# A change to a kernel

A Trainium2 kernel in Tile. Each change is traced through the code before it is run; then its result is given, and at the end why.

## The inputs

From the reference program:

~~~python
kernel_name = 'mk_recurrent_d1_jaxref_r2_9a3359'
_drawn_inputs = setup_inputs
def setup_inputs(seed: int=0):
    np.random.seed(seed)
    _w = jnp.asarray
    def _L0_attn_setup():
        import jax, jax.numpy as jnp
        import numpy as np
        D_MODEL = 512
        N_HEADS = 16
        D_K = D_MODEL // N_HEADS
        WINDOW = 256
        NEG_INF = -1e+30
        key = jax.random.key(seed)
        ks = jax.random.split(key, 9)
        d = D_MODEL
        scale = 0.02
        return {'x': jax.random.normal(ks[0], (1, 1024, d), dtype=jnp.float32), 'Wq': jax.random.normal(ks[1], (d, d), dtype=jnp.float32) * scale, 'bq': jax.random.normal(ks[2], (d,), dtype=jnp.float32) * scale, 'Wk': jax.random.normal(ks[3], (d, d), dtype=jnp.float32) * scale, 'bk': jax.random.normal(ks[4], (d,), dtype=jnp.float32) * scale, 'Wv': jax.random.normal(ks[5], (d, d), dtype=jnp.float32) * scale, 'bv': jax.random.normal(ks[6], (d,), dtype=jnp.float32) * scale, 'Wo': jax.random.normal(ks[7], (d, d), dtype=jnp.float32) * scale, 'bo': jax.random.normal(ks[8], (d,), dtype=jnp.float32) * scale}
    _L0_attn_in = _L0_attn_setup()
    def _L0_ffn_setup():
        import jax, jax.numpy as jnp
        import numpy as np
        MAX_VAL = 100.0
        key = jax.random.key(seed)
        k1, k2, k3 = jax.random.split(key, 3)
        B, S, D_IN, D_OUT = (4, 4096, 512, 512)
        x = jax.random.normal(k1, (B, S, D_IN), dtype=jnp.float32)
        weights = jax.random.normal(k2, (D_OUT, D_IN), dtype=jnp.float32)
        scale = jnp.ones((D_OUT,), dtype=jnp.float32)
        bias = jax.random.normal(k3, (D_OUT,), dtype=jnp.float32)
        return {'x': x, 'weights': weights, 'scale': scale, 'bias': bias}
    _L0_ffn_in = _L0_ffn_setup()
    _d = {'L0_attn_x': _L0_attn_in['x'], 'L0_attn_Wq': _L0_attn_in['Wq'], 'L0_attn_bq': _L0_attn_in['bq'], 'L0_attn_Wk': _L0_attn_in['Wk'], 'L0_attn_bk': _L0_attn_in['bk'], 'L0_attn_Wv': _L0_attn_in['Wv'], 'L0_attn_bv': _L0_attn_in['bv'], 'L0_attn_Wo': _L0_attn_in['Wo'], 'L0_attn_bo': _L0_attn_in['bo'], 'L0_ffn_weights': _L0_ffn_in['weights'], 'L0_ffn_scale': _L0_ffn_in['scale'], 'L0_ffn_bias': _L0_ffn_in['bias']}
    _x0 = _d['L0_attn_x']
    _d['L0_attn_x'] = jax.random.normal(jax.random.fold_in(jax.random.key(seed), 1), (8, 1024, 512), dtype=_x0.dtype)
    del _x0
    return _d
def setup_inputs(seed=0):
    import zlib
    import numpy as np
    out = dict(_drawn_inputs(seed))
    spreads = {'L0_ffn_scale': (1.0, 0.2)}
    factors = {'L0_attn_bq': 22.212, 'L0_attn_bk': 64.0, 'L0_ffn_bias': 3.253}
    for name, (base, spread) in spreads.items():
        noise = np.random.default_rng([zlib.crc32(name.encode()), seed]).standard_normal(out[name].shape)
        drawn = base * np.exp(spread * noise) if base else spread * noise
        out[name] = jnp.asarray(drawn.astype(out[name].dtype))
    for name, factor in factors.items():
        out[name] = (out[name] * factor).astype(out[name].dtype)
    return out
~~~

## The kernel

This version passes the check below. Parts that the changes do not touch are left out, as marked.

~~~python
import math
from contextlib import ExitStack
import concourse.bass as bass
import concourse.tile as tile
from concourse import mybir
from concourse.masks import make_identity
from concourse._compat import with_exitstack
F32 = mybir.dt.float32
F32R = mybir.dt.float32r
BF16 = mybir.dt.bfloat16
AF = mybir.ActivationFunctionType
ALU = mybir.AluOpType
AX = mybir.AxisListType
P = 128
B = 8
L = 1024
D = 512
H = 16
DK = D // H
WINDOW = 256
NT = L // P
NC = D // P
NH = P // DK
HALF = 512
# ... lines 25 to 57 left out
LAST = {1: 6, 0: 8}
TOTAL = {1: 0, 0: 7}
@with_exitstack
def tile_gated_window_attention(
    ctx: ExitStack,
    tc: tile.TileContext,
    x: bass.AP,
    wq: bass.AP,
    bq: bass.AP,
    wk: bass.AP,
    bk: bass.AP,
    wv: bass.AP,
    bv: bass.AP,
    wo: bass.AP,
    bo: bass.AP,
    fw: bass.AP,
    fscale: bass.AP,
    fbias: bass.AP,
    out: bass.AP,
):
    nc = tc.nc
    PSUM = bass.MemoryType.PSUM
    def pool(name, bufs, **kw):
        return ctx.enter_context(tc.tile_pool(name=name, bufs=bufs, **kw))
    const = pool("const", 1)
    xpool = pool("xpool", 5)
    xres = pool("xres", 3)
# ... lines 85 to 98 stand in the diff
    ctx.enter_context(tc.manual_schedule())
    def head_rows(h):
        return slice(h * DK, (h + 1) * DK)
    def bank(name, dtype=F32, n=512):
        return ps_t.tile([P, n], dtype, tag="bank", name=name)
    def temp(name):
        return tmp.tile([P, D], F32, tag="tmp", name=name)
# ... lines 106 to 108 left out
    def load_x(b, it):
        where, tag = (vpool, "v") if (b, it // 4) == (0, 1) else (xpool, "x")
        t = where.tile([P, D], F32, tag=tag, name=f"x_{b}_{it}")
        nc.sync.dma_start(t, tokens(x, b, it))
        xt[b, it] = t
    staged = {}
    def fetch_weight(name, src, tiles, queue):
        staged[name] = [t[:, o, :] for t in tiles for o in range(t.shape[1])]
        n = D // len(tiles)
        for i, t in enumerate(tiles):
            queue.dma_start(t, src[i * n : (i + 1) * n, :].rearrange("(o p) d -> p o d", p=P))
    def chunks(where, tag, name):
        t = where.tile([P, NC, D], F32, tag=tag, name=name)
        return [t[:, 0:2, :], t[:, 2:4, :]]
    for it in range(4):
        load_x(0, it)
    fetch_weight("wk", wk, chunks(probs, "p", "wk_st"), nc.scalar)
    bias_r = temp("bias_r")[0 : 3 * NC, 0:P]
    for i, src in enumerate((bq, bk, bv)):
        nc.scalar.dma_start(bias_r[i * NC : (i + 1) * NC, :], src.rearrange("(c p) -> c p", p=P))
    bias_c = const.tile([P, 3 * NC], F32, name="bias_c")
    bq_c, bk_c, bv_c = (bias_c[:, i * NC : (i + 1) * NC] for i in range(3))
    for it in range(4, NT):
        load_x(0, it)
    fetch_weight("wq", wq, chunks(probs, "p", "wq_st"), nc.sync)
    fetch_weight("wv", wv, chunks(total, "total1", "wv_st"), nc.sync)
    fetch_weight("fw", fw, chunks(total, "total0", "fw_st"), nc.sync)
    rows = {}
    for name, src in (("fscale", fscale), ("fbias", fbias), ("bo", bo)):
        t = const.tile([P, D], F32, name=f"{name}_r")
        nc.sync.dma_start(t, src.partition_broadcast(P))
# ... lines 140 to 146 stand in the diff
    identb = const.tile([P, P], BF16, name="identb")
    neg_half = const.tile([P, 4], F32, name="neg_half")
    nc.gpsimd.memset(neg_half, -0.5)
    ones = const.tile([P, DK], F32, name="ones")
    nc.gpsimd.memset(ones, 1.0)
    neg1 = const.tile([P, P], BF16, name="neg1")
    nc.gpsimd.memset(neg1, -1.0)
    after = const.tile([P, P], BF16, name="after")
    place_of = const.tile([P, P], BF16, name="place_of")
    stage = temp("stage")[:, 0:P]
    nc.gpsimd.memset(after, 0.0)
    nc.gpsimd.memset(stage, 0.0)
    for h in range(NH):
        own = after[h * MT : (h + 1) * MT, :].rearrange("r (m w) -> r m w", w=NW)
# ... lines 161 to 164 left out
    def more_constants():
        nc.vector.tensor_copy(identb, ident)
        for h in range(NH):
            own = slice(h * MT, (h + 1) * MT)
            nc.vector.tensor_copy(
                stage[own, :].rearrange("r (m w) -> r m w", w=NW),
                ident[own, own].unsqueeze(2).to_broadcast([MT, MT, NW]),
            )
        nc.vector.tensor_copy(place_of, stage)
    class Work:
        def __init__(
            self, cost, run, split=None, edge=False, late=False, ready=None, turn=False,
            opens=False, closes=False, slow=False,
        ):
            self.cost, self.run, self.split = cost, run, split
            self.edge, self.late, self.turn = edge or turn, late, turn
            self.opens, self.closes, self.slow = opens, closes, closes and slow
            self.ready = ready or (lambda: True)
            self.early = False
    wT = {}
    copies = [0]
    def evacuate(dst, src):
        copies[0] += 1
        if copies[0] % 2:
            nc.vector.tensor_copy(dst, src)
        else:
            nc.scalar.copy(dst, src)
# ... lines 192 to 200 stand in the diff
            else:
                ps = bank(f"{name}T_{c}")
            for o in range(NC):
                nc.tensor.transpose(
                    ps[:, o * P : (o + 1) * P], staged[name][o][:, c * P : (c + 1) * P], ident
                )
            if name == "fw":
                sg = temp(f"sign_{c}")
                nc.vector.tensor_scalar(sg, ps, 0.0, 2.0, ALU.is_ge, ALU.mult)
# ... lines 210 to 220 stand in the diff
        mv, rstd, shift_by = {}, {}, {}
        def stats(i, it):
            if i == 0:
                mv[0] = small.tile([P, 4, 2], F32, tag="mv", name=f"mv_{b}_{half}")
            st = small.tile([P, 6], F32, tag="st", name=f"st_{b}_{it}")
            nc.vector.bn_stats(st, xt[b, it])
            nc.vector.bn_aggr(mv[0][:, i, :], st)
        def scale(lo=0, hi=4):
            if lo == 0:
                rstd[0] = small.tile([P, 4], F32, tag="rstd", name=f"rstd_{b}_{half}")
            r = rstd[0][:, lo:hi]
            nc.gpsimd.tensor_scalar(r, mv[0][:, lo:hi, 1], EPS, None, ALU.add)
# ... lines 233 to 235 left out
            shift_by[0] = small.tile([P, 4], F32, tag="nmr", name=f"nmr_{b}_{half}")
            scaled.add((b, half))
            nc.gpsimd.tensor_tensor(shift_by[0], mv[0][:, :, 0], rstd[0], ALU.mult)
            nc.gpsimd.tensor_scalar(shift_by[0], shift_by[0], -1.0, None, ALU.mult)
        def normalise(i, it):
            x = xt[b, it]
            normed.add((b, it))
# ... lines 243 to 250 left out
        def turn(i, it):
            if (b, half) not in xnT:
                xnT[b, half] = seq.tile([P, NC, HALF], F32, tag="xnT", name=f"xnT_{b}_{half}")
            turned.add((b, it))
            ps = bank(f"xnT_ps_{b}_{it}")
            x = xt.pop((b, it))
            normed.discard((b, it))
            for c in range(NC):
                nc.tensor.transpose(ps[:, c * P : (c + 1) * P], x[:, c * P : (c + 1) * P], ident)
            nc.scalar.copy(
                xnT[b, half][:, :, i * P : (i + 1) * P], ps.rearrange("p (c t) -> p c t", c=NC)
            )
# ... lines 263 to 268 left out
    def xn_cols(b, it):
        return xnT[b, it // 4][:, :, (it % 4) * P : (it % 4 + 1) * P]
    vt, qt, kt, gd = {}, {}, {}, {}
    def product(name, pairs, cost, after, ready=None, slow=False):
        hold = []
        n = len(pairs)
        def chunk(i, lo=0, hi=512):
            if i == 0 and lo == 0:
                hold.append(bank(name))
            lhsT, rhs = pairs[i]()
            for q in range(NH):
                cols = head_rows(q)
                nc.tensor.matmul(
                    hold[0][cols, lo:hi], lhsT=lhsT[:, cols], rhs=rhs[:, lo:hi],
                    start=(i == 0 and lo == 0), stop=(i == n - 1), skip_group_check=True,
                )
            if i == n - 1 and hi == 512:
                after(hold[0])
        def work(i):
            def piece(lo, hi, split=None):
                return Work(
                    (hi - lo) / 512 * cost, lambda: chunk(i, lo, hi), split, ready=ready,
                    opens=i == 0 and lo == 0, closes=i == n - 1 and hi == 512, slow=slow,
                )
            def split(part):
                at = min(max(64 * math.ceil(part / cost * 8 - 0.3), 192), 320)
# ... lines 295 to 311 stand in the diff
            if (b, g) not in into:
                into[b, g] = qk.tile([P, L], F32, tag=which, name=f"{which}_{b}_{g}")
            nc.scalar.activation(
                into[b, g][:, half * HALF : (half + 1) * HALF], ps, AF.Identity,
                bias=bias[:, g : g + 1], scale=1.0,
            )
        return product(
            f"{which}_ps_{b}_{g}_{half}",
            [
                (lambda c=c: (wT[w][:, c, g * P : (g + 1) * P], xnT[b, half][:, c, :]))
                for c in range(NC)
            ],
            0.86,
# ... lines 325 to 336 stand in the diff
            y[0] = temp(f"y_{b}_{it}")
            nc.vector.tensor_tensor(ps, ps, rows["fscale"], ALU.mult)
            nc.vector.tensor_tensor(y[0], ps, rows["fbias"], ALU.add)
            nc.gpsimd.tensor_scalar(y[0], y[0], MAX_VAL, -MAX_VAL, ALU.min, ALU.max)
        def squash():
            t[0] = temp(f"t_{b}_{it}")
            nc.scalar.activation(t[0], y[0], AF.Tanh, scale=0.5)
        def finish():
            nc.vector.scalar_tensor_tensor(t[0], t[0], 1.0, y[0], ALU.add, ALU.mult)
            if b not in gd:
                gd[b] = spill.tile([NT, P, D], F32, tag="g", name=f"g_{b}")
            nc.sync.dma_start(gd[b][it], t[0])
        squash = Work(0, squash, ready=lambda: 0 in y)
        finish = Work(0, finish, ready=lambda: 0 in t)
        hold = []
        def passes(i):
            if i == 0:
                hold.append(bank(f"y_ps_{b}_{it}"))
            for c in range(NC):
                nc.tensor.matmul(
                    hold[0], lhsT=part[i][:, c, :], rhs=wT["fw"][:, c, :],
# ... lines 358 to 363 stand in the diff
            passes(1)
        if plain:
            main = product(
                f"y_ps_{b}_{it}",
                [(lambda c=c: (xn_cols(b, it)[:, c, :], wT["fw"].bitcast(F32)[:, c, :]))
                 for c in range(NC)],
                0.86,
                after,
                slow=True,
            )
            return None, main, squash, finish
        halves = [
            Work(1.0, lambda: passes(0), edge=True, ready=lambda: bool(part), opens=True),
            Work(1.0, lambda: passes(1), ready=lambda: bool(hold), closes=True, slow=True),
        ]
        main = Work(
# ... lines 380 to 386 stand in the diff
    pm = const.tile([P, 2, NT, NH], F32, name="pm")
    nc.gpsimd.memset(pm, LOWEST)
    shift = {}
    def quad(name):
        return ps_q.tile([P, NH, 512], F32, tag="quad", name=name)
    def maxima_quad(b, g, n):
        sc = quad(f"s_{b}_{g}_{n}")
        at, fresh = 0, False
        for i, lo, hi in S_QUADS[n]:
            w = hi - lo
            if lo <= i * P < hi:
                for h in range(NH):
                    nc.tensor.matmul(
                        sc[:, h, at + w - P : at + w],
                        lhsT=place_of[head_rows(h), :],
                        rhs=after[head_rows(h), :],
                        start=not fresh,
                        stop=False,
                        skip_group_check=True,
# ... lines 406 to 408 left out
        at = 0
        for i, lo, hi in S_QUADS[n]:
            w = hi - lo
            for h in range(NH):
                nc.tensor.matmul(
# ... lines 414 to 418 left out
                    skip_group_check=True,
# ... lines 420 to 422 left out
        at = 0
# ... lines 424 to 429 left out
    def shift_parts(half):
        its = slice(half * 4, half * 4 + 4)
        m = small.tile([P, 4, NH, 4], F32, tag="m", name="m", bufs=2)
        part = mt.rearrange("p i (h r) -> p i h r", h=NH)[:, its]
        both = pm.rearrange("p c i h -> p i h c")[:, its]
        def reduce(out, of, op=ALU.add, **kw):
# ... lines 436 to 444 left out
    def shift_rows(b, g, half):
        ps = bank(f"mT_ps_{b}_{g}_{half}", BF16)
# ... lines 447 to 452 left out
        at, segs = 0, []
# ... lines 454 to 458 left out
    def probs_quad(b, g, n):
        segs, width = segments(n)
        sc = quad(f"t_{b}_{g}_{n}")
        for k, (f, j, lo, w, at) in enumerate(segs):
            for h in range(NH):
                r = slice(h * DK, h * DK + 3)
                nc.tensor.matmul(
# ... lines 466 to 470 left out
                    skip_group_check=True,
                )
        for f, j, lo, w, at in segs:
            if j * P >= f * HALF:
                for h in range(NH):
                    nc.tensor.matmul(
# ... lines 477 to 481 left out
                        skip_group_check=True,
                    )
        for f, j, lo, w, at in segs:
            q0 = f * HALF + lo
            for h in range(NH):
                nc.tensor.matmul(
# ... lines 488 to 492 left out
                    skip_group_check=True,
# ... lines 494 to 502 left out
    aT = {}
    def attend_quad(b, g, n):
        segs, _ = segments(n)
        for k, (f, j, lo, w, at) in enumerate(segs):
# ... lines 507 to 509 left out
            for h in range(NH):
                nc.tensor.matmul(
# ... lines 512 to 516 left out
                    skip_group_check=True,
                )
    def add_probs(b, g, n):
        def add(f, m, lo, w, at):
            t, p = pts[b, g, TOTAL[f]], pts[b, g, m]
            n_at_once = max(HALF // w, 1)
            for h in range(0, NH, n_at_once):
                hs = slice(h, h + n_at_once)
                nc.gpsimd.tensor_tensor(
                    t[:, hs, lo : lo + w], t[:, hs, lo : lo + w], p[:, hs, at : at + w], ALU.add
                )
        for f, j, lo, w, at in segments(n)[0]:
            if n > TOTAL[f]:
                add(f, n, lo, w, at)
        for f in (0, 1):
            if n == TOTAL[f]:
                for early in range(FIRST[f], n):
                    for f2, j, lo, w, at in segments(early)[0]:
# ... lines 535 to 541 stand in the diff
        for h in range(NH):
            nc.tensor.matmul(
                ps[head_rows(h), :],
                lhsT=ones,
                rhs=pts[b, g, TOTAL[f]][:, h, :],
                start=True,
                stop=True,
                skip_group_check=True,
            )
        keep_sum(b, g, f, ps)
    sums = {}
    def sum_quad(b, g, n):
        segs, _ = segments(n)
        for k, (f, j, lo, w, at) in enumerate(segs):
            first = n == FIRST[f]
            last = n == LAST[f] and all(s[0] != f for s in segs[k + 1 :])
            if first:
                sums[f] = bank(f"sum_{b}_{g}_{f}")
            for h in range(NH):
                nc.tensor.matmul(
                    sums[f][head_rows(h), lo : lo + w],
# ... lines 563 to 566 left out
                    skip_group_check=True,
# ... lines 568 to 573 left out
    def normalise_heads(b, g, f, part=None):
        cols = slice(0, HALF) if part is None else slice(part * P, (part + 1) * P)
        nc.vector.tensor_tensor(
            aT[b, g, f][:, cols], av[b, g, f][:, cols], aT[b, g, f][:, cols], ALU.mult
        )
    back = {}
    def output_work(b, it):
        def fetch():
            g = xres.tile([P, D], F32, tag="io", name=f"gb_{b}_{it}")
            nc.sync.dma_start(g, gd[b][it])
            xr = xres.tile([P, D], F32, tag="io", name=f"xb_{b}_{it}")
            nc.sync.dma_start(xr, tokens(x, b, it))
            back[it] = g, xr
        def after(ps):
            gb, xr = back.pop(it)
            s = temp(f"s_{b}_{it}")
            nc.vector.tensor_tensor(ps, ps, rows["bo"], ALU.add)
            nc.vector.tensor_tensor(s, ps, gb, ALU.mult)
            nc.gpsimd.tensor_tensor(s, s, xr, ALU.add)
            nc.sync.dma_start(tokens(out, b, it), s)
        pairs = [
# ... lines 595 to 601 stand in the diff
        def ahead():
            nc.gpsimd.tensor_tensor(s, gb, rows["bo"], ALU.mult)
            nc.gpsimd.tensor_tensor(xr, xr, s, ALU.add)
        def rest():
            for part, queue in enumerate((nc.sync, nc.scalar)):
                at = slice(part * 256, part * 256 + 256)
                ps = bank(f"o_ps_{b}_{it}_{part}")
                for g in range(NC):
                    for h in range(NH):
                        cols = slice((it % 4) * P + h * DK, (it % 4) * P + (h + 1) * DK)
                        nc.tensor.matmul(
                            ps[head_rows(h), 0:256],
                            lhsT=aT[b, g, it // 4][:, cols],
                            rhs=wT["wo"][:, g, at],
                            start=(g == 0),
                            stop=(g == NC - 1),
                            skip_group_check=True,
                        )
                nc.vector.tensor_tensor(s[:, at], ps[:, 0:256], gb[:, at], ALU.mult)
                nc.vector.tensor_tensor(s[:, at], s[:, at], xr[:, at], ALU.add)
                queue.dma_start(tokens(out, b, it)[:, :, at], s[:, at])
        return ahead, rest
    def row_work():
        wide = []
        def spread():
            wide.append(temp("bvb").rearrange("p (c t) -> p c t", c=NC))
# ... lines 628 to 651 stand in the diff
    )
    class Block:
        def __init__(self, at, main):
            self.at, self.main, self.head, self.tail = at, main, [], []
            self.early = False
        def work(self):
            def free(fns):
                return [fn if isinstance(fn, Work) else Work(0, fn) for fn in fns]
            works = free(self.head) + self.main + free(self.tail)
            for w in works:
# ... lines 662 to 667 stand in the diff
        for word in text.split():
            kind, number = word[0], word.strip("'")[1:]
            bb = b + word.count("'")
            i = len(blocks)
            if kind == "|":
                for block in blocks:
                    block.early = block.early or block.at == (b, g)
                continue
            if kind == "N":
                half = int(number)
                stats, scale, normalise, turn = norm_work(b + 1, half)
                for k in range(4):
                    done = lambda key=(b + 1, 4 * half + k): key in normed
                    there = lambda key=(b + 1, 4 * half + k): key in xt
                    link(
                        i - 5 + (2 + k // 2 if half else 0) + k // 2,
                        Work(0, stats[k], late=True, ready=there),
                    )
                    by = lambda key=(b + 1, half): key in scaled
                    link(i + half + max(1, k), Work(0, normalise[k], ready=by))
                    link(i + half + 2 + k, Work(0.5, turn[k], turn=True, ready=done))
                link(i - 2 + 2 * half, Work(0, scale, late=True, ready=there))
                continue
            if kind == "-":
                main = []
# ... lines 693 to 704 stand in the diff
            else:
# ... lines 706 to 712 stand in the diff
    for b in range(B):
        for g in range(NC):
            n0 = len(blocks)
            plan(b, g, (OPENING if b == 0 else STEADY if b + 1 < B else CLOSING)[g])
            if b + 1 == B:
                continue
            if g == 0:
                for it in range(4):
                    link(n0 + 1 + it, lambda b=b, it=it: load_x(b + 1, it))
            elif g == 1:
                for k in range(4):
                    ready = lambda key=(b + 1, k - 1): key[1] < 0 or key in turned
                    fn = lambda b=b, it=4 + k: load_x(b + 1, it)
                    link(n0 + 5 + k, Work(0, fn, ready=ready), True)
    for i, fn, tail in links:
        block = blocks[min(max(i, 0), len(blocks) - 1)]
        if isinstance(fn, Work) and fn.cost:
            block.main.insert(len(block.main) - 1, fn)
        elif tail or i >= len(blocks):
            block.tail.append(fn)
        else:
            block.head.append(fn)
    def beside(b, g):
        return [work for block in blocks if block.at == (b, g) for work in block.work()]
    class Beside:
        def __init__(self, work, own):
            self.work = list(work)
            self.own = list(own)
# ... lines 741 to 743 left out
        def closes_slowly(self, want):
            for w in self.work:
                want -= w.cost
                if w.slow or want < 0:
                    return w.slow and want > -0.1
            return False
        def fill(self, want, kept=None, early=False, turns=1):
            spent, edge, put_off = 0.0, [], []
            since, slow, next_open = 9.0, False, False
            while self.work:
                w = self.work[0]
                if early and not w.early:
                    break
                free = w.cost == 0
                if not (free or w.turn or w.ready()):
                    while edge:
                        edge.pop(0).run()
                if not w.ready() or w.turn and turns < 1:
                    if not (free or w.turn):
                        break
                    turns = 0 if w.turn else turns
                    put_off.append(self.work.pop(0))
                    continue
                if w.late:
# ... lines 768 to 773 stand in the diff
                    else:
                        w.run()
                elif spent > want - (0.3 if w.cost == 1 else 0.1):
                    break
                elif w.split:
                    self.work[0:1] = w.split(want - spent)
                    for part in self.work[:2]:
                        part.early = w.early
                    continue
                elif w.edge:
                    edge.append(w)
                else:
# ... lines 786 to 791 stand in the diff
                turns -= w.turn
                spent += w.cost
                self.work.pop(0)
            again = []
            for w in edge:
                if w.turn and next_open and (slow or since < 0.8):
                    again.append(w)
                else:
                    w.run()
            self.work[0:0] = again + put_off
            if again:
                spent -= sum(w.cost for w in again)
# ... lines 804 to 809 stand in the diff
            old = (b, g) != (0, 0)
            own = [0.35, 0, 0.86 * old, 0, 0, 0, 0, 0.35, 0.86]
            sides[b, g] = Beside(beside(b, g), own)
        return sides[b, g]
    norms = [norm_work(0, half) for half in range(2)]
    warm = bank("warm")
    for _ in range(24):
        nc.tensor.transpose(warm[:, 0:P], ident, ident)
    for fn in turn_weight("wk"):
        fn()
    ps = bank("bias_ps")
    nc.tensor.transpose(ps[:, 0 : 3 * NC], bias_r, ident[0 : 3 * NC, 0 : 3 * NC])
    nc.scalar.copy(bias_c, ps[:, 0 : 3 * NC])
    stats, scale, normalise, turn = norms[0]
# ... lines 824 to 829 left out
    for k in range(4):
        turn[k]()
# ... lines 832 to 839 left out
    for fn in turn_weight("wq"):
        fn()
    for w in heads_work(0, 0, 0, "q"):
        w.run()
    for k in range(4):
        norms[1][2][k]()
        norms[1][3][k]()
    for w in heads_work(0, 0, 1, "q"):
        w.run()
# ... lines 849 to 862 stand in the diff
        if n == 6:
            shift_parts(1)
        if n == NQ - 1:
            shift_parts(0)
        start.fill(start.share())
        if n == 7:
            shift_rows(0, 0, 1)
    start.fill(1e9)
    steps = [(b, g, n) for b in range(B) for g in range(NC) for n in range(NQ)]
    for s, (b, g, n) in enumerate(steps):
        last = (b, g) == (B - 1, NC - 1)
        nxt = None if last else (b, g + 1) if g + 1 < NC else (b + 1, 0)
        old = None if (b, g) == (0, 0) else (b, g - 1) if g else (b - 1, NC - 1)
        turn = {0: (b, g, 0), 7: (*nxt, 1) if nxt else None}.get(n)
        add = {LAST[1] + 2: None if last else (b, g, 1), 2: (*old, 0) if old else None}.get(n)
        now, kept = side(b, g), []
        mine = now.own[0]
        share = now.share()
        line = [now, side(*nxt)] if nxt else [now]
        def fill(want, kept=None, turns=1):
            spent = 0.0
# ... lines 884 to 890 stand in the diff
        if s:
            attend_quad(*steps[s - 1])
            if last and n:
                sum_quad(*steps[s - 1])
            else:
                add_probs(*steps[s - 1])
        if add:
            sum_keys(*add)
            invert(*add, 0)
# ... lines 900 to 902 left out
        first = nxt is not None and turn and now.closes_slowly(1.2 - mine)
        if first:
            shift_rows(*turn)
# ... lines 906 to 910 left out
        if turn and not first:
# ... lines 912 to 918 left out
        if add:
            invert(*add, 1)
# ... lines 921 to 927 left out
                normalise_heads(*old, 0)
        if last and n == LAST[1] + 1:
            for part in range(4):
                invert(b, g, 1, part)
            normalise_heads(b, g, 1)
        for w in kept:
# ... lines 934 to 943 stand in the diff
                    w.early = True
                side(*nxt).work[0:0] = now.work
            continue
        for w in behind[:2]:
            w.run()
        del behind[:2]
    b, g = B - 1, NC - 1
# ... lines 951 to 955 left out
    for i, it in enumerate(order):
# ... lines 957 to 961 left out
        if it == order[-1]:
            rest()
            continue
# ... lines 965 to 984 left out
def kernel(**inputs):
# ... lines 986 to 992 left out
    for name in _INS:
        a = _np.ascontiguousarray(inputs[name])
        arrays[f"in_{name}_dram"] = a
        args.append(
            nc.dram_tensor(
# ... lines 998 to 1000 left out
    for i, (shape, dtype) in enumerate(_OUTS):
        dt = _mybir.dt.from_np(_np.dtype(dtype))
        args.append(nc.dram_tensor(f"out_{i}_dram", shape, dt, kind="ExternalOutput").ap())
# ... lines 1004 to 1008 left out
~~~

## The check

Each version is built for the chip and then run in the instruction-level simulator with its race detector on. The run must end, and the outputs must be finite and agree with the reference within bounds. A version can fail by a data race, a semaphore race, a deadlock, NaN or inf, wrong values, a read of memory that it has not written, or a refusal by the build. The simulator fills memory that was never written with NaN and refuses most reads of bytes that still belong to an earlier tile. Tile gives a tile its slot at its first write; tiles of one tag take their slots in the order in which the code first writes them, while other ready work may be reordered; a deadlock over slots is found when the kernel is built.

## Change 1, to the kernel above

~~~diff
--- before.py
+++ after.py
@@ -85,14 +85,18 @@
     seq = pool("seq", 2)
     vpool = pool("vpool", 12)
     qk = pool("qk", 3)
-    heads = pool("heads", 6)
+    heads = pool("heads", 5)
     probs = pool("probs", 2)
     total = pool("total", 1)
     tmp = pool("tmp", 5)
     parts = pool("parts", 1)
+    part_sums = pool("part_sums", 1)
+    sums_p = pool("sums", 1)
+    wvo = pool("wvo", 1)
     rows_p = pool("rows", 1)
     small = pool("small", 4)
     spill = pool("spill", 2, space=bass.MemoryType.DRAM)
+    kept_w = pool("kept_w", 1, space=bass.MemoryType.DRAM)
     ps_q = pool("ps_q", 1, space=PSUM)
     ps_a = pool("ps_a", 2, space=PSUM)
     ps_t = pool("ps_t", 2, space=PSUM)
@@ -140,7 +144,9 @@
         rows[name] = t
     fetch_weight(
         "wo", wo,
-        [heads.tile([P, 1, D], F32, tag="a0", name=f"wo_st_{o}") for o in range(NC)], nc.sync,
+        [
+            heads.tile([P, 1, D], F32, tag="a0", name=f"wo_st_{o}", bufs=6) for o in range(NC)
+        ], nc.sync,
     )
     ident = const.tile([P, P], F32, name="ident")
     make_identity(nc, ident)
@@ -192,9 +198,11 @@
     def turn_weight(name):
         def turn(c):
             if c == 0:
-                wT[name] = const.tile(
-                    [P, NC, D], F32R if name == "fw" else F32, name=f"{name}T"
-                )
+                if name == "wo":
+                    shared_tile(name)
+                else:
+                    dtype = F32R if name == "fw" else F32
+                    wT[name] = const.tile([P, NC, D], dtype, name=f"{name}T")
             dst = wT[name]
             if name == "wk" and c % 2:
                 ps = ps_a.tile([P, 512], F32, tag="av", name=f"wkT_{c}")
@@ -210,11 +218,55 @@
                 nc.vector.tensor_scalar(dst[:, c, :], sg, -1.0, None, ALU.add)
             elif name == "wo":
                 nc.scalar.mul(dst[:, c, :], ps, 0.5)
+                wb["turned"] = c
             elif name == "wk":
                 nc.scalar.copy(dst[:, c, :], ps)
             else:
                 evacuate(dst[:, c, :], ps)
         return [lambda c=c: turn(c) for c in range(NC)]
+    BLOCKS = ("A11", "A12", "A22", "S1", "S2", "S3", "S4")
+    wb, weight_d = {}, {}
+    def shared_tile(name):
+        wb["name"] = None
+        t = wvo.tile([P, len(BLOCKS) * D], F32, tag="w", name=f"{name}_shared")
+        if name == "wv":
+            wb["tile"] = t
+            for i, block in enumerate(BLOCKS):
+                wb[block] = t[:, i * D : (i + 1) * D].rearrange("p (c e) -> p c e", c=2)
+        else:
+            wb["tile"] = t[:, 0 : NC * D]
+            wT["wo"] = wb["tile"].rearrange("p (c e) -> p c e", c=NC)
+    def turn_blocks():
+        def turn(c):
+            if c == 0:
+                shared_tile("wv")
+                t = heads.tile([P, D], F32, tag="a1", name="a21", bufs=5)
+                wb["A21"] = t.rearrange("p (c e) -> p c e", c=NC // 2)
+            ps = bank(f"wvT_{c}")
+            for o in range(NC):
+                nc.tensor.transpose(
+                    ps[:, o * P : (o + 1) * P], staged["wv"][o][:, c * P : (c + 1) * P], ident
+                )
+            low, high = (("A11", "A21"), ("A12", "A22"))[c // 2]
+            nc.scalar.copy(wb[low][:, c % 2, :], ps[:, 0:256])
+            nc.vector.tensor_copy(wb[high][:, c % 2, :], ps[:, 256:512])
+        return [lambda c=c: turn(c) for c in range(NC)]
+    def sum_blocks():
+        for out, a, b, op in (
+            ("S1", "A21", "A22", ALU.add),
+            ("S3", "A11", "A21", ALU.subtract),
+            ("S2", "S1", "A11", ALU.subtract),
+            ("S4", "A12", "S2", ALU.subtract),
+        ):
+            nc.vector.tensor_tensor(wb[out], wb[a], wb[b], op)
+    def keep_weight(name):
+        weight_d[name] = kept_w.tile(list(wb["tile"].shape), F32, tag=name, name=f"{name}_d")
+        nc.sync.dma_start(weight_d[name], wb["tile"])
+        wb["name"] = name
+    def load_weight(name):
+        shared_tile(name)
+        nc.sync.dma_start(wb["tile"], weight_d[name])
+        wb["name"] = name
     xnT, scaled, normed, turned = {}, set(), set(), set()
     def norm_work(b, half):
         its = range(4 * half, 4 * half + 4)
@@ -295,17 +347,87 @@
                 return [piece(0, at), piece(at, 512)]
             return piece(0, 512, split)
         return [work(i) for i in range(n)]
-    def values_work(b, it):
-        def after(ps):
-            vt[b, it] = vpool.tile([P, D], F32, tag="v", name=f"v_{b}_{it}")
-            nc.scalar.copy(vt[b, it], ps)
-        return product(
-            f"v_ps_{b}_{it}",
-            [(lambda c=c: (xn_cols(b, it)[:, c, :], wT["wv"][:, c, :])) for c in range(NC)],
-            0.86,
-            after,
-            lambda: (b, it) in turned,
-        )
+    def plus(out, a, b):
+        nc.vector.tensor_tensor(out, a, b, ALU.add)
+    def plus_halves(out, ps):
+        nc.vector.tensor_reduce(out, ps.rearrange("p (n e) -> p e n", n=2), AX.X, ALU.add)
+    class Pair:
+        def __init__(self, name, x, there, close):
+            self.name, self.x, self.there = name, x, there
+            self.prepared = False
+            self.t, hold = {}, []
+            phases = (
+                (("X11", "A11"), ("T2", "S2")),
+                (("T3", "S3"), ("T1", "S1")),
+                (("T4", "A22"), ("X22", "S4")),
+                (("X21", "A12"),),
+            )
+            def matmul(k, part, c):
+                if part == 0 and c == 0:
+                    hold.append(bank(f"{name}_ps_{k}"))
+                lhs, rhs = phases[k][part]
+                for q in range(NH):
+                    cols = head_rows(q)
+                    nc.tensor.matmul(
+                        hold[k][cols, part * 256 : part * 256 + 256],
+                        lhsT=self.t[lhs][:, c, cols], rhs=wb[rhs][:, c, :],
+                        start=(part == 0 and c == 0), stop=(c == 1), skip_group_check=True,
+                    )
+                if part + 1 == len(phases[k]) and c == 1:
+                    close(k, hold[k])
+            ready = lambda: self.prepared and wb["name"] == "wv"
+            atoms = [
+                Work(
+                    0.43, lambda k=k, part=part, c=c: matmul(k, part, c), ready=ready,
+                    opens=part == 0 and c == 0, closes=part + 1 == len(parts_k) and c == 1,
+                    slow=True,
+                )
+                for k, parts_k in enumerate(phases)
+                for part in range(len(parts_k))
+                for c in range(2)
+            ]
+            self.halves = [atoms[:8], atoms[8:]]
+        def prepare(self):
+            t = self.t
+            t.update(self.x())
+            for i in range(1, 5):
+                t[f"T{i}"] = sums_p.tile([P, 2, P], F32, tag=f"t{i}", name=f"{self.name}_t{i}")
+            for out, a, b in (
+                ("T1", "X12", "X11"), ("T2", "X22", "T1"), ("T3", "X22", "X12"), ("T4", "X21", "T2"),
+            ):
+                nc.gpsimd.tensor_tensor(t[out], t[a], t[b], ALU.subtract)
+            self.prepared = True
+        def then_prepare(self, other):
+            self.halves[1].insert(2, Work(0, other.prepare, ready=other.there))
+    LO, HI = slice(0, 256), slice(256, 512)
+    def part_sum(name, i):
+        return part_sums.tile([P, 256], F32, tag=f"u{i}", name=f"{name}_u{i}")
+    def values_pair(b, i, j):
+        name = f"v_{b}_{i}"
+        u = {}
+        def x():
+            return {
+                f"X{d + 1}{n + 1}": xn_cols(b, it)[:, 2 * d : 2 * d + 2, :]
+                for d in range(2) for n, it in enumerate((i, j))
+            }
+        def close(k, ps):
+            if k == 0:
+                u[0], u[1] = part_sum(name, 0), part_sum(name, 1)
+                plus_halves(u[1], ps)
+                nc.scalar.copy(u[0], ps[:, LO])
+            elif k == 1:
+                for it in (i, j):
+                    vt[b, it] = vpool.tile([P, D], F32, tag="v", name=f"v_{b}_{it}")
+                u[2], u[3] = part_sum(name, 2), part_sum(name, 3)
+                plus(u[2], ps[:, LO], u[1])
+                plus(vt[b, j][:, HI], ps[:, HI], u[2])
+                plus(u[3], ps[:, HI], u[1])
+            elif k == 2:
+                plus(vt[b, i][:, HI], ps[:, LO], u[2])
+                plus(vt[b, j][:, LO], ps[:, HI], u[3])
+            else:
+                plus(vt[b, i][:, LO], ps[:, LO], u[0])
+        return Pair(name, x, lambda: (b, i) in turned and (b, j) in turned, close)
     def heads_work(b, g, half, which):
         w, bias, into = {"q": ("wq", bq_c, qt), "k": ("wk", bk_c, kt)}[which]
         def after(ps):
@@ -325,12 +447,14 @@
             after,
             lambda: all((b, half * 4 + i) in turned for i in range(4)),
         )
+    busy, gate_order = set(), []
     def gate_work(b, it, plain=False):
         part, y, t = {}, {}, {}
         def split():
+            busy.add(gate_order.pop(0))
             src = xn_cols(b, it)
             for i in range(2):
-                part[i] = parts.tile([P, NC, P], F32R, tag=f"x{i}", name=f"x{i}_{b}_{it}", bufs=2)
+                part[i] = parts.tile([P, NC, P], F32R, tag=f"x{i}", name=f"x{i}_{b}_{it}")
             nc.scalar.copy(part[0], src)
             nc.gpsimd.tensor_tensor(part[1], src, part[0].bitcast(F32), ALU.subtract)
         def after(ps):
@@ -358,6 +482,7 @@
                     start=(i == 0 and c == 0), stop=(i == 1 and c == NC - 1),
                 )
             if i:
+                busy.clear()
                 after(hold[0])
         def both():
             passes(0)
@@ -380,7 +505,10 @@
             2.0, both, lambda _: halves, edge=True, ready=lambda: bool(part),
             opens=True, closes=True, slow=True,
         )
-        split = Work(0, split, ready=lambda: (b, it) in turned)
+        gate_order.append((b, it))
+        split = Work(
+            0, split, ready=lambda: (b, it) in turned and not busy and gate_order[0] == (b, it)
+        )
         return split, [main], squash, finish
     mt = const.tile([P, NT, P], BF16, name="mt")
     nc.gpsimd.memset(mt, 0.0)
@@ -535,7 +663,9 @@
                         if f2 == f:
                             add(f, early, lo, w, at)
     def keep_sum(b, g, f, ps):
-        aT[b, g, f] = heads.tile([P, HALF], F32, tag=f"a{f}", name=f"aT_{b}_{g}_{f}")
+        aT[b, g, f] = heads.tile(
+            [P, HALF], F32, tag=f"a{f}", name=f"aT_{b}_{g}_{f}", bufs=5 if f else 6
+        )
         nc.scalar.copy(aT[b, g, f], ps)
     def sum_keys(b, g, f):
         ps = bank(f"sum_{b}_{g}_{f}")
@@ -595,7 +725,8 @@
             (lambda g=g: (aT[b, g, it // 4][:, (it % 4) * P : (it % 4 + 1) * P], wT["wo"][:, g, :]))
             for g in range(NC)
         ]
-        return fetch, product(f"o_ps_{b}_{it}", pairs, 0.86, after, lambda: it in back, True)
+        ready = lambda: it in back and wb["name"] == "wo"
+        return fetch, product(f"o_ps_{b}_{it}", pairs, 0.86, after, ready, True)
     def last_output(b, it):
         gb, xr = back.pop(it)
         s = temp(f"s_{b}_{it}")
@@ -628,24 +759,27 @@
             nc.vector.tensor_copy(wide[0], bv_c.unsqueeze(2).to_broadcast([P, NC, P]))
         def after(ps):
             nc.vector.scalar_tensor_tensor(rows["bo"], rows["bo"], 0.5, ps, ALU.mult, ALU.add)
-        return spread, product(
-            "bo_ps", [(lambda c=c: (wide[0][:, c, :], wT["wo"][:, c, :])) for c in range(NC)], 0.86, after,
-            lambda: bool(wide), True,
+        there = lambda: wb["turned"] == NC - 1
+        pairs = [(lambda c=c: (wide[0][:, c, :], wT["wo"][:, c, :])) for c in range(NC)]
+        return (
+            [Work(0, spread, ready=there)]
+            + product("bo_ps", pairs, 0.86, after, lambda: bool(wide), True)
+            + [Work(0, lambda: keep_weight("wo"), ready=there)]
         )
     STEADY = (
-        "V4 G2 V5 q20 | V7 G3 V6 k20 q21 G4 k21",
-        "O4 G5 O5 | q30 N0 k30 O6 q31 G6 k31 G7",
-        "N1 O7 O0 | O1 k00' V0' q00' O2 O3 q01'",
-        "k01' V1' | q11' G0' V2' k10' G1' V3' k11' q10'",
+        "V45 G2 | q20 V67 Lo G3 k20 q21 G4 k21",
+        "O4 O5 G5 O6 O7 | q30 N0 k30 q31 G6 k31 N1 G7",
+        "O0 O1 O2 O3 Lv | k00' q00' k01' q01'",
+        "V01' G0' | q11' V23' k10' G1' k11' q10'",
     )
     OPENING = (
-        "V2 G0 V3 V4 G1 V5 V7 V6 G2 k20 q21 k21",
-        "G3 q20 q30 N0 k30 | G4 q31 G5 k31 G6 V0'",
-        "G7 N1 V1' | k00' q00' W0 V2' W1 V3' W2 q01' W3",
-        "k01' G0' R | q11' k10' G1' k11' q10'",
+        "V23 G0 V45 | V67 G1 k20 G2 q21 k21",
+        "G3 W0 q20 W1 G4 | q30 W2 N0 k30 W3 R G5 q31 Lv N1 G6 k31",
+        "G7 V01' | k00' q00' k01' q01'",
+        "G0' V23' | q11' k10' G1' k11' q10'",
     )
     CLOSING = (
-        "V4 V5 | q20 V7 V6 k20 q21 k21",
+        "V45 V67 Lo | q20 k20 q21 k21",
         "O4 O5 | q30 k30 O6 q31 O7 k31",
         "H2 O0 H3 O1 H4 O2 H5 O3 H6 H7 |",
         "-",
@@ -662,6 +796,7 @@
                 w.early = self.early
             return works
     blocks, links = [], []
+    pairs = [values_pair(0, 0, 1)]
     def link(i, fn, tail=False):
         links.append((i, fn, tail))
     def plan(b, g, text):
@@ -693,12 +828,23 @@
             elif kind in "qk":
                 main = heads_work(bb, int(number[0]), int(number[1]), kind)
             elif kind == "V":
-                main = values_work(bb, int(number))
+                pair = values_pair(bb, *(int(n) for n in number))
+                pairs[-1].then_prepare(pair)
+                pairs.append(pair)
+                blocks.append(Block((b, g), pair.halves[0]))
+                main = pair.halves[1]
+            elif kind == "L":
+                blocks[-1].main.append(
+                    Work(
+                        0, lambda name=f"w{number}": load_weight(name),
+                        ready=lambda name=f"w{number}": name in weight_d,
+                    )
+                )
+                continue
             elif kind == "W":
                 main = [Work(0.5, turn_weight("wo")[int(number)], edge=True)]
             elif kind == "R":
-                spread, main = row_work()
-                link(i - 3, spread)
+                main = row_work()
             elif kind == "O":
                 fetch, main = output_work(b - 1, int(number))
                 link(i - 1, fetch)
@@ -706,7 +852,7 @@
                 split, main, squash, finish = gate_work(bb, int(number), kind == "H")
                 if split is not None:
                     link(i - 3, split)
-                later = 1 if b in (0, B - 1) else 0
+                later = 1 if b == 0 else 0
                 link(i + 2 + later, squash)
                 link(i + 3 + later, finish)
             blocks.append(Block((b, g), main))
@@ -768,6 +914,8 @@
                     behind.append(w)
                 elif free and kept is not None:
                     kept.append(w)
+                elif w.opens and shut["banks"] == 2:
+                    break
                 elif free or spent + w.cost <= want + 0.1:
                     if w.edge:
                         edge.append(w)
@@ -786,6 +934,9 @@
                     w.run()
                 if w.opens:
                     next_open = since < 9
+                    shut["banks"] = 2 * (shut["banks"] > 0)
+                if w.closes and w.slow and shut["beside"] and shut["banks"] == 0:
+                    shut["banks"] = 1
                 since += w.cost
                 if w.closes:
                     since, slow, next_open = 0.0, w.slow, False
@@ -804,6 +955,7 @@
                 spent += self.fill(want - spent, kept, early, 0)
             return spent
     behind = []
+    shut = {"beside": False, "banks": 0}
     sides = {}
     def side(b, g):
         if (b, g) not in sides:
@@ -849,14 +1001,14 @@
     def woven(works, turns):
         turns = [Work(0.5, fn) for fn in turns]
         return works[:2] + turns[:1] + works[2:] + turns[1:]
-    wv_turns, fw_turns = turn_weight("wv"), turn_weight("fw")
+    wv_turns, fw_turns = turn_blocks(), turn_weight("fw")
     start = heads_work(0, 0, 1, "k")
     start += woven(heads_work(0, 1, 1, "q"), wv_turns[:2])
     start += woven(heads_work(0, 1, 0, "k"), wv_turns[2:])
-    start += values_work(0, 0)
+    start += [Work(0, sum_blocks), Work(0, lambda: keep_weight("wv")), Work(0, pairs[0].prepare)]
     start += woven(heads_work(0, 1, 1, "k"), fw_turns[:2])
     start += woven(heads_work(0, 1, 0, "q"), fw_turns[2:])
-    start += values_work(0, 1)
+    start += pairs[0].halves[0] + pairs[0].halves[1]
     start = Beside(start, [0] * NQ)
     for n in range(NQ):
         maxima_quad(0, 0, n)
@@ -884,7 +1036,7 @@
             for one in line:
                 if spent < want - 0.1:
                     spent += one.fill(want - spent, kept, one is not now, turns)
-                if one.work:
+                if any(w.cost for w in one.work):
                     break
             return spent
         probs_quad(b, g, n)
@@ -934,10 +1086,12 @@
             w.run()
         spent = now.fill(1e9) if n == NQ - 1 else 0.0
         if nxt:
+            shut.update(beside=True, banks=0)
             want = max(share, 2.45 if len(S_QUADS[n]) > 1 else 2.35) - spent
             want -= fill(want)
             if want > 0.5:
                 want -= fill(want, turns=2)
+            shut.update(beside=False, banks=0)
         if n == NQ - 1:
             if nxt:
                 for w in now.work:
~~~

### Trace

1. Hunks in order.
   - Pools: `heads` default 6 to 5; new `part_sums`, `sums_p`, `wvo`, each with one buffer; a DRAM pool `kept_w`.
   - `wo_st` tiles keep `bufs=6` on tag a0.
   - `turn_weight`: "wo" now goes to a shared tile, and `wb["turned"]` is recorded.
   - New `shared_tile`, `turn_blocks`, `sum_blocks`, `keep_weight`, `load_weight`.
   - `values_work` is replaced by `Pair`/`values_pair`: seven block products.
   - Gate: `parts` 2 to 1 buffers, guarded by `busy` and `gate_order`.
   - `keep_sum` sets a0 to 6 and a1 to 5 buffers.
   - Output work waits on `wb["name"] == "wo"`; `row_work` returns a list.
   - Plan strings, the V/L/R branches and `later`.
   - `fill` gains `shut`; the `line` loop tests costed work only; the start list changes.

2. Space. Removed: two [P,4,512] F32 weights, 16384 bytes; one buffer each of x0 and x1, 4096; one a1 slot, 2048. Total 22528. Added: `wvo` 7*512*4 = 14336; u0..u3 at 1024 each, 4096; t1..t4 at 2*128*4 each, 4096. Total 22528. Net growth is zero, and PSUM pools are unchanged.

3. Is the algebra right? In `turn_blocks`, chunk c of the input features lands on partitions and output features on columns, so c = 0,1 gives A11 (low outputs) and A21 (high), and c = 2,3 gives A12 and A22. X{d}{n} is feature half d, token tile n. Wanted: C_en = sum over d of A_ed X_dn.
   S1=A21+A22, S2=S1-A11, S3=A11-A21, S4=A12-S2; T1=X12-X11, T2=X22-T1, T3=X22-X12, T4=X21-T2.
   Phase 0 gives P1 = A11X11 and P6 = S2T2; u1 = P1+P6, u0 = P1.
   Phase 1 gives P7 = S3T3 and P5 = S1T1; u2 = P7+u1, `vt[b, j][HI]` = P5+u2 = C22, u3 = P5+u1.
   Phase 2: `vt[b, i][HI]` = A22T4+u2 = C21, T4 carrying the reversed sign; `vt[b, j][LO]` = S4X22+u3 = C12.
   Phase 3: P2+P1 = C11. All four blocks are right, in fp32.

4. Accumulation in one bank: columns 0:256, then 256:512, with `start` only at part 0, c 0. Each of four q matmuls clears its own quadrant over the whole bank. By the Trainium skill's PSUM page a later matmul overwrites where the bit is clear, so part 1 at c=0 overwrites and c=1 adds. Columns are disjoint, so nothing is lost.

5. Operands. `plus` reads one PSUM tensor and one SBUF tensor on VectorE; `plus_halves` reduces a PSUM view along the free axis; GpSimd's `prepare` reads only SBUF. The PSUM page forbids PSUM on GpSimd and a second PSUM tensor on VectorE; neither occurs.

6. Are all 3584 columns written before `keep_weight("wv")`? The four turns write A11, A12, A22; `sum_blocks` writes S1, S2, S3, S4; both precede it in `start`. A21 lies in an a1 slot and is read by S1 and S3 only, so no `Pair` phase needs it later and it is released.

7. Can the single t1..t4 slots deadlock? `then_prepare` inserts at index 2 of the second half. Fourteen atoms: 0..3 use X11 and T2, 4..7 T3 and T1, 8..9 T4. The next prepare therefore comes after the last T read; if delayed, it only moves later. The new pair's atoms need `self.prepared`. u0..u3 are last read by phase 3 at the latest and rewritten at the next pair's phase 0 at the earliest. This closes.

8. Can the shared weight tile be replaced while still needed? Opening: V01 to V67 precede W0 in list order; W0..W3 write wo; R reads it; `keep_weight("wo")` stands before Lv. If a free work goes to `kept`, the order within `kept` stays. Steady: V67, Lo, O4..O7, O0..O3, Lv, V01', V23', and V45 next batch. Atoms test `wb["name"] == "wv"`, outputs test "wo", and an unready atom or output breaks the fill. Last batch: Lo, then every output. The loop passing over a side with only free work left does not bypass these tests. Views `wb[rhs]` and `wT["wo"]` are looked up at run time, so reloads are seen.

9. `wb["turned"]` is read in a ready test: could the key be absent? It is set when W0 runs, and R sits behind W0, q20, W1 and more, with about 3.4 of q20 between. W0 is deferred only within one fill, so it should have run by then; a single unlimited fill over the block would be the exposure.

10. `parts` with one buffer: `split` runs only when `busy` is empty and its key is first; `passes(1)` clears. Two splits cannot both enter `kept`, since the second fails `gate_order[0]`. Plain gates never enter the list. This closes.

11. `vt` is entered at phase 1, but low halves are written at phases 2 and 3. Does attention read one in between? Widths: half 1 has 5*512+384+256+128 and half 0 has 512+384+256+128, together nine quads of 512, agreeing with `LAST` and `TOTAL`. The old opening order V4, V5, V7, V6 suggests quad n uses key tile n up to 4, then 5 with 7, then 6. Quad n is attended one step later. Opening: V23 ends at cost 6, V45 near 14, V67 near 20, against a total near 34 over nine steps, about 3.8 each: tile 2 is due at step 3 (11 spent), tile 4 at step 5 (19), tiles 5 and 7 at step 6 (23). Steady: V67 ends near 17.5 of 32, due at step 6. The order holds, with modest margin; `segments` is left out.

12. `vpool` has 12 slots: eight of the batch plus V01', V23' make 12; V45 taken early at the end of g=3 needs two slots, freed by tiles 4, 5 and 7 at steps 5 and 6. Tag a1 has five: four old plus g=0's new one; O4..O7 cost about 16 with G5 and lead g=1, so they end before the next keep at n=8. `xnT`: the N0 turns follow k30 by two blocks, the N1 turns follow G7. Consistent.

13. Banks: a pair holds one at a time, and turns, sums and gates close theirs at once, so two suffice. `shut` only stops an opening and is reset each step.

14. Weighing: no certain fault appears. The riskiest new access is attention reading a half-written `vt`, closed by the cost order of step 11; next comes the `wvo` reload, closed by `wb["name"]` and list order. The forecast is a pass, with residual doubt over scheduling in the unprinted lines.

Verdict before the run: it passes the check (chance of passing: 73 in 100).

### Result

The version passed the check.

## Why change 1 passed

A near version deadlocked:

~~~text
DeadlockException: Deadlock detected!
Tile xb_0_3_5121 (needed by I-5122, InstDMACopy from kernel.py::711) is waiting for a slot of tag 'io' of pool 'xres' (bufs=3); all of that tag's slots are held by gb_0_2_5055, gb_0_3_5119, xb_0_2_5057.
Tile aT_1_1_0_5166 (needed by I-5167, InstTensorCopy from kernel.py::665) is waiting for a slot of tag 'a0' of pool 'heads' (bufs=5); all of that tag's slots are held by aT_0_0_0_1727, aT_0_1_0_2472, aT_0_2_0_3155, aT_0_3_0_3799, aT_1_0_0_4474.
Tile o_ps_0_3_5197 (needed by I-5198, InstMatmult from kernel.py::331) is waiting for a slot of tag 'bank' of pool 'ps_t' (bufs=2); all of that tag's slots are held by o_ps_0_2_5123, sum_1_1_0_5161.
[cut]
~~~

From that version to this one:

~~~diff
--- before.py
+++ after.py
@@ -145,5 +145,7 @@
     fetch_weight(
         "wo", wo,
-        [heads.tile([P, 1, D], F32, tag="a0", name=f"wo_st_{o}") for o in range(NC)], nc.sync,
+        [
+            heads.tile([P, 1, D], F32, tag="a0", name=f"wo_st_{o}", bufs=6) for o in range(NC)
+        ], nc.sync,
     )
     ident = const.tile([P, P], F32, name="ident")
@@ -239,5 +241,5 @@
             if c == 0:
                 shared_tile("wv")
-                t = heads.tile([P, D], F32, tag="a1", name="a21")
+                t = heads.tile([P, D], F32, tag="a1", name="a21", bufs=5)
                 wb["A21"] = t.rearrange("p (c e) -> p c e", c=NC // 2)
             ps = bank(f"wvT_{c}")
@@ -662,5 +664,7 @@
                             add(f, early, lo, w, at)
     def keep_sum(b, g, f, ps):
-        aT[b, g, f] = heads.tile([P, HALF], F32, tag=f"a{f}", name=f"aT_{b}_{g}_{f}")
+        aT[b, g, f] = heads.tile(
+            [P, HALF], F32, tag=f"a{f}", name=f"aT_{b}_{g}_{f}", bufs=5 if f else 6
+        )
         nc.scalar.copy(aT[b, g, f], ps)
     def sum_keys(b, g, f):
~~~

The place most easily broken is tag `a0`. `keep_sum` for f=0 runs one head group late, at n=2 of the next group. When it writes `aT_1_1_0`, in group g=2, batch 0's four `aT_0_g_0` are still owed to `O0 O1 O2 O3`, which the new plan also puts in g=2, and `aT_1_0_0` waits for batch 1's outputs. That makes 4+1+1 = 6 live tiles. `bufs=5 if f else 6` supplies six, and `wo_st` carries the same `bufs=6` on that tag.

The near version left `a0` at the pool default of 5. Its message lists exactly those five holders. The sum's copy to `aT_1_1_0` could get no slot, so `sum_1_1_0` kept one `bank`. `o_ps_0_3`, the last reader of batch 0's `a0` tiles, then waited for a bank held by `o_ps_0_2` and `sum_1_1_0`. The link through `o_ps_0_2` and `io` is cut, so that part is only likely.

Tag `a1` can stay at 5: `keep_sum` for f=1 runs at n=8 of the same group, and in `STEADY` `O4 O5 G5 O6 O7` fills the front of g=1, so only 4+1 are live. `CLOSING` places `O6` and `O7` later in g=1; that five slots suffice there rests on the pass. The rule, that a tile waits at its first write for a free slot of its tag, comes from the message; the counts come from the code.

On a chip. No chip run of this version is shown, and a pass in the simulator leaves that open.

The trace in hindsight. Step 12 came closest: it counted `a1` correctly as four old plus one. Its reason, that O4 to O7 lead g=1, holds in `STEADY` only: `CLOSING` has `O4 O5 | q30 k30 O6 q31 O7 k31`. No step counted `a0`, the tag on which the near version died.

Step 13 is false: "turns, sums and gates close theirs at once". A sum's bank closes only after `keep_sum` has an `aT` slot, and the message shows `sum_1_1_0` holding one. A gate can be split into `halves`, which open in one work and close in another.

Step 11 rested on a guess at `segments`, which is left out, and step 9 left its absent-key doubt open. The pass settles both for the simulated run, along with the `wvo` reload of step 8. The byte total of step 2, the algebra of step 3 and the costs of step 11 recount correctly.

To carry over. When a change trims a pool or moves the work that last reads its tiles, count the live tiles of each tag separately at each first write, including tiles kept one group late, and check that the last reader needs no PSUM bank held by the waiting writer.
